# A change to a kernel

A Trainium2 kernel in raw Bass. Each change is traced through the code before it is run; then its result is given, and at the end why.

## The inputs

The reference program's inputs, by name, type and shape:

~~~text
x: float32 [32, 128, 128]
ctx_1024: float32 [32, 77, 128]
mask_BxSxS2_ik0: int32 [32, 128, 77]
mask_1x1xSxS2_ik0: int32 [1, 1, 128, 77]
L0_xattn_Wq: float32 [128, 1024]
L0_xattn_Wk: float32 [128, 1024]
L0_xattn_Wv: float32 [128, 1024]
L0_xattn_Wo: float32 [1024, 128]
L0_ffn_kernel: float32 [128, 128]
L0_ffn_bias: float32 [128]
L0_ffn_a: float32 [128, 16]
L0_ffn_b: float32 [16, 128]
L1_xattn_Wq_w: float32 [128, 128]
L1_xattn_Wq_b: float32 [128]
L1_xattn_Wk_w: float32 [128, 128]
L1_xattn_Wk_b: float32 [128]
L1_xattn_Wv_w: float32 [128, 128]
L1_xattn_Wv_b: float32 [128]
L1_xattn_Wo_w: float32 [128, 128]
L1_xattn_Wo_b: float32 [128]
L1_ffn_w_gate: float32 [512, 128]
L1_ffn_w_up: float32 [512, 128]
L1_ffn_w_down: float32 [128, 512]
~~~

## The kernel

This version passes the check below. Parts that the changes do not touch are left out, as marked.

~~~python
import math
from contextlib import ExitStack
import numpy as np
import concourse.bass as bass
from concourse import mybir
ALU = mybir.AluOpType
ACT = mybir.ActivationFunctionType
F32 = mybir.dt.float32
BF16 = mybir.dt.bfloat16
F32R = mybir.dt.float32r
I32 = mybir.dt.int32
AX = mybir.AxisListType.X
R_ADD = bass.bass_isa.ReduceOp.add
R_MAX = bass.bass_isa.ReduceOp.max
B, S, D, KL = 32, 128, 128, 77
PAIRS = B // 2
# ... lines 17 to 19 left out
FF = 512
EPS = 1e-5
MASKED = -float(2 ** 30)
MAGIC = 1.5 * 2.0 ** 23
# ... lines 24 to 64 left out
class Steps:
    def __init__(self, engine, sem):
        self.engine, self.sem, self.n, self.base = engine, sem, 0, 0
    def did(self, instruction):
        self.n += 1
        return instruction.then_inc(self.sem, 1)
    def wait(self):
        self.engine.wait_ge(self.sem, self.base + self.n)
    def link(self, instruction):
        self.did(instruction)
        self.wait()
    def enter(self, i, first, per):
        self.before, self.per = self.n, per
# ... lines 78 to 82 left out
    sb = lambda name, shape, dt: ctx.enter_context(nc.sbuf_tensor(name, shape, dt))
# ... lines 84 to 103 left out
class FfnWeights:
    def __init__(self, nc, ctx, t):
        sb = lambda name, shape, dt: ctx.enter_context(nc.sbuf_tensor("f0_" + name, shape, dt))
# ... lines 107 to 109 left out
        self.row_max, self.turned, self.lora_sbuf, self.lora_done, self.ready = (
            ctx.enter_context(nc.semaphore("f0_" + n))
            for n in ("row_max", "turned", "lora_sbuf", "lora_done", "w_ready"))
    def row_maxima(self, dve):
        dve.wait_ge(self.t["later_in"], self.t["later_all"])
        self.nc.vector.tensor_reduce(self.w_max[:], self.t["f0"]["w"][:], AX, ALU.max,
                                     apply_absolute_value=True).then_inc(self.row_max, 1)
    def quantise(self, dve, steps, bank):
# ... lines 118 to 121 left out
        steps.wait()
# ... lines 123 to 127 left out
    def add_lora(self, dve, steps, bank):
        w = self.t["f0"]["w"]
        steps.wait()
        dve.wait_ge(self.lora_done, 1)
        self.nc.vector.tensor_tensor(w[:], bank[:, 2 * D:3 * D], w[:], ALU.add).then_inc(self.ready, 1)
    def turn(self, pe, bank):
        tensor, ident = self.nc.tensor, self.t["ident"]
        pe.wait_ge(self.row_max, 1)
        tensor.transpose(bank[:, 0:D], self.w_max[:].broadcast_to([D, D]), ident[:])
        tensor.transpose(bank[0:16, D:2 * D], self.t["f0"]["lora_a"][:], ident[:]).then_inc(self.turned, 1)
# ... lines 138 to 141 left out
class Layer1Start:
    def __init__(self, nc, ctx, t):
        sb = lambda name, shape, dt: ctx.enter_context(nc.sbuf_tensor("s1_" + name, shape, dt))
        sem = lambda name: ctx.enter_context(nc.semaphore("s1_" + name))
# ... lines 146 to 149 left out
        self.st6, self.mv = sb("st6", [S, 2, 6], F32), sb("mv", [S, 2, 2], F32)
        self.var, self.rstd = sb("var", [S, 2], F32), sb("rstd", [S, 2], F32)
        self.xhat = sb("xhat", [S, 2, D], F32)
        self.masks_ready, self.stats_ready, self.rstd_ready, self.xhat_ready, self.bias_added, self.turned = (
            sem(n) for n in ("masks_ready", "stats_ready", "rstd_ready", "xhat_ready", "bias_added", "turned"))
    def masks(self, dve, steps):
        vector, am, kept = self.nc.vector, self.am, self.kept
        dve.wait_ge(self.t["later_in"], self.t["later_all"])
        steps.link(vector.memset(am[:], 0.0))
        steps.did(vector.memset(self.ampad[:], MASKED))
        steps.link(vector.tensor_scalar(am[:, 0:KL], self.t["a1"]["mask"][:], 0.0, MASKED, ALU.is_equal, ALU.mult))
        steps.did(vector.tensor_copy(self.ampad[:, 0:KL], am[:, 0:KL]))
        steps.link(vector.tensor_reduce(kept[:], am[:, 0:KL], AX, ALU.max))
        steps.link(vector.tensor_scalar(kept[:], kept[:], -1.0, float(np.float32(1) / np.sqrt(np.float32(DK1))),
                                        ALU.is_ge, ALU.mult))
        vector.tensor_scalar(self.kept_row[:], self.t["ident"][:], 0.0, kept[:, 0:1], ALU.mult, ALU.add).then_inc(
            self.masks_ready, 1)
    def statistics(self, steps, p):
        vector = self.nc.vector
        for j in range(2):
            steps.did(vector.bn_stats(self.st6[:, j, :], self.t["x"][:, 2 * p + j, :]))
        steps.wait()
        steps.did(vector.memset(self.var[:], EPS))
        for j in range(2):
            steps.did(vector.bn_aggr(self.mv[:, j, :], self.st6[:, j, :]))
        steps.wait()
        vector.tensor_scalar(self.var[:], self.mv[:, :, 1], EPS, None, ALU.add).then_inc(self.stats_ready, 1)
    def deviation(self, pool, p):
        pool.wait_ge(self.stats_ready, p + 1)
        self.nc.gpsimd.tensor_tensor(self.rstd[:], self.var[:], self.t["minus_half"][:, 0:2], ALU.pow).then_inc(
            self.rstd_ready, 1)
    def rows(self, dve, steps, p):
        dve.wait_ge(self.rstd_ready, p + 1)
        dve.wait_ge(self.turned, p)
        for j in range(2):
            last = self.nc.vector.tensor_scalar(self.xhat[:, j, :], self.t["x"][:, 2 * p + j, :], self.mv[:, j, 0:1],
                                                self.rstd[:, j:j + 1], ALU.subtract, ALU.mult)
            if j == 0:
                steps.did(last)
        last.then_inc(self.xhat_ready, 1)
    def bias(self, pool, p, bias, ready):
        pool.wait_ge(*ready)
        pool.wait_ge(self.xhat_ready, p + 1)
        rows = self.t["x"][:, bass.ds(2 * p, 2), :]
        self.nc.gpsimd.tensor_tensor(rows, rows, bias[:].broadcast_to([S, 2, D]), ALU.add).then_inc(self.bias_added, 1)
class LastFfnFront:
    G = 4
    def __init__(self, nc, ctx, t):
        sb = lambda name, shape, dt: ctx.enter_context(nc.sbuf_tensor("f1_" + name, shape, dt))
        sem = lambda name: ctx.enter_context(nc.semaphore("f1_" + name))
        G, NC = self.G, FF // 128
        self.nc, self.t, self.w_in = nc, t, t["f1"]
        self.w_q = [sb(n, [128, NC, 128], BF16) for n in ("wg_q", "wu_q", "wd_q")]
        self.wT = [sb(n, [128, NC, 128], BF16) for n in ("wgT", "wuT", "wdT")]
        self.w_abs, self.w_mean, self.w_inv = (sb(n, [128, 3], F32) for n in ("w_abs", "w_mean", "w_inv"))
        self.down_step = sb("down_step", [128, 1], F32)
        self.plus_magic, self.minus_magic = sb("plus_magic", [128, 1, 1], F32), sb("minus_magic", [128, 1], F32)
        self.st6, self.mv = sb("st6", [S, G, 6], F32), sb("mv", [S, G, 2], F32)
        self.var, self.rstd = sb("var", [S, G], F32), sb("rstd", [S, G, 1], F32)
        self.xhat = sb("xhat", [S, G, D], F32)
# ... lines 210 to 215 stand in the diff
            sem(n) for n in ("stats_ready", "rstd_ready", "scale_ready", "xt_ready", "x_turned", "xqT_ready", "steps_ready"))
    def weight_sum(self, dve, steps, n):
        dve.wait_ge(self.t["later_in"], self.t["later_all"])
        last = self.nc.vector.tensor_reduce(self.w_abs[:, n:n + 1], self.w_in[n][:].rearrange("p c d -> p (c d)"), AX,
                                            ALU.add, apply_absolute_value=True)
        if n < 2:
            steps.did(last)
        else:
            last.then_inc(self.w_sums, 1)
    def magic(self, pool):
        self.nc.gpsimd.memset(self.plus_magic[:], MAGIC).then_inc(self.magic_set, 1)
        self.nc.gpsimd.memset(self.minus_magic[:], -MAGIC).then_inc(self.magic_set, 1)
# ... lines 228 to 233 left out
    def weight_steps(self, dve, steps, bank):
        vector = self.nc.vector
        dve.wait_ge(self.w_means, 1)
        vector.tensor_reduce(self.w_mean[:], bank[:, 0:3 * D].rearrange("p (n d) -> p n d", d=D), AX,
                             ALU.add).then_inc(self.means_read, 1)
        dve.wait_ge(self.means_read, 1)
        steps.link(vector.tensor_scalar(self.w_mean[:], self.w_mean[:], 1.0 / (FF * D), 1e-5, ALU.mult, ALU.max))
        steps.did(vector.tensor_scalar(self.down_step[:], self.w_mean[:, 2:3], 1.0 / 127.0, None, ALU.mult))
        steps.link(vector.reciprocal(self.w_inv[:], self.w_mean[:]))
    def quantise_weight(self, steps, n):
        vector, w = self.nc.vector, self.w_in[n]
        steps.link(vector.tensor_scalar(w[:], w[:], self.w_inv[:, n:n + 1], MAGIC, ALU.mult, ALU.add))
        steps.link(vector.tensor_scalar(w[:], w[:], MAGIC, 1.0, ALU.subtract, ALU.min))
# ... lines 247 to 259 left out
    def gather(self, steps, g, some):
        for j in some:
            steps.did(self.nc.vector.bn_stats(self.st6[:, j, :], self.t["x"][:, self.G * g + j, :]))
    def aggregate(self, steps):
        vector = self.nc.vector
        steps.wait()
        steps.did(vector.memset(self.var[:], EPS))
        for j in range(self.G):
            steps.did(vector.bn_aggr(self.mv[:, j, :], self.st6[:, j, :]))
    def variances(self, steps):
        vector = self.nc.vector
        steps.wait()
        vector.tensor_scalar(self.var[:], self.mv[:, :, 1], EPS, None, ALU.add).then_inc(self.stats_ready, 1)
    def inverse_deviation(self, pool, g):
        pool.wait_ge(self.stats_ready, g + 1)
        self.nc.gpsimd.tensor_tensor(self.rstd[:, :, 0], self.var[:], self.t["minus_half"][:, 0:self.G], ALU.pow).then_inc(
            self.rstd_ready, 1)
    def normalised_rows(self, dve, steps, g):
        dve.wait_ge(self.rstd_ready, g + 1)
        if not isinstance(g, int) or g > 0:
            dve.wait_ge(self.xt_ready, g)
        for j in range(self.G):
            steps.did(self.nc.vector.tensor_scalar(self.xhat[:, j, :], self.t["x"][:, self.G * g + j, :], self.mv[:, j, 0:1],
                                                   self.rstd[:, j, :], ALU.subtract, ALU.mult))
    def row_maxima(self, steps):
        steps.wait()
        steps.did(self.nc.vector.tensor_reduce(self.x_max[:], self.xhat[:], AX, ALU.max, apply_absolute_value=True))
    def row_steps(self, steps, g):
        vector = self.nc.vector
        steps.wait()
        steps.link(vector.tensor_scalar(self.step[:], self.x_max[:], 1e-5, 1.0 / 127.0, ALU.max, ALU.mult))
        vector.reciprocal(self.x_scale[:, :, 0], self.step[:]).then_inc(self.scale_ready, 1)
        steps.did(vector.tensor_copy(self.x_step[:, bass.ds(self.G * g, self.G)], self.step[:]))
    def weighted_steps(self, steps, lo, hi):
        vector, part = self.nc.vector, slice(lo, hi)
        steps.wait()
        vector.tensor_scalar(self.g_step[:, part], self.x_step[:, part], self.w_mean[:, 0:1], None, ALU.mult)
        vector.tensor_scalar(self.u_step[:, part], self.x_step[:, part], self.w_mean[:, 1:2], None,
                             ALU.mult).then_inc(self.steps_ready, 1)
    def round_rows(self, act, g, some):
        act.wait_ge(self.scale_ready, g + 1)
        for j in some:
            last = self.nc.scalar.activation(self.xt[:, j, :], self.xhat[:, j, :], ACT.Identity, bias=self.plus_magic[:, 0, :],
                                             scale=self.x_scale[:, j, :])
        if j == self.G - 1:
            last.then_inc(self.xt_ready, 1)
    def rows(self, pe, g, bank):
        pe.wait_ge(self.xt_ready, g + 1)
# ... lines 308 to 310 left out
    def rows_in(self, act, g, bank):
        act.wait_ge(self.x_turned, g + 1)
        self.nc.scalar.activation(self.xqT[:, bass.ds(self.G * g, self.G), :], bank[:].rearrange("p (j s) -> p j s", s=S),
                                  ACT.Identity, bias=self.minus_magic[:, 0:1]).then_inc(self.xqT_ready, 1)
def layer0_attention(nc, ctx, t):
    sb = lambda name, shape, dt: ctx.enter_context(nc.sbuf_tensor("a0_" + name, shape, dt))
    sem = lambda name: ctx.enter_context(nc.semaphore("a0_" + name))
# ... lines 318 to 325 left out
    xhat = sb("xhat", [S, 2, D], F32)
# ... lines 327 to 346 left out
    mv = sb("mv", [S, 2, 2], F32)
    kept = sb("kept", [S, 2], F32)
    var = sb("var", [S, 2], F32)
    rstd = sb("rstd", [S, 2], F32)
    scale = sb("scale", [S, 2], F32)
# ... lines 352 to 355 left out
    bank = t["bank"]
    pa, ps, po = bank[0:2], bank[2:5], bank[5:8]
    first_weights_in, weights_in, inputs_in = sem("first_weights_in"), sem("weights_in"), [sem(f"inputs_in{i}") for i in range(2)]
    WEIGHTS = 16 * 4
    x_first_in, x_in = sem("x_first_in"), sem("x_in")
    setup = sem("setup")
    stats_ready, rstd_ready, xhat_ready = sem("stats_ready"), sem("rstd_ready"), sem("xhat_ready")
    a_full, a_free = [sem(f"a_full{i}") for i in range(2)], [sem(f"a_free{i}") for i in range(2)]
    s_full, s_free = [sem(f"s_full{i}") for i in range(3)], [sem(f"s_free{i}") for i in range(3)]
    values_full, normalised, turned_full, turned_in, out_full, out_added = (
        sem(n) for n in ("values_full", "normalised", "turned_full", "turned_in", "out_full", "out_added"))
    roped, k_roped, cast_done, half_done = sem("roped"), sem("k_roped"), sem("cast_done"), sem("half_done")
    weights_split, values_split, hi_ready, ctx_ready = (sem(n) for n in ("weights_split", "values_split", "hi_ready", "ctx_ready"))
    dve_step, pool_step = sem("dve_step"), sem("pool_step")
# ... lines 370 to 388 left out
    def pairs_loop(engine, slot, steps=None, per=0):
# ... lines 390 to 415 left out
    def sync(sp, second):
        def load(p, P):
            sp.dma_start(ctx_in[P][:], t["ctx"][bass.ds(2 * p, 2)].rearrange("b k d -> k b d")).then_inc(inputs_in[P], 16)
            sp.dma_start(mask_in[P][:], t["mask0"][bass.ds(2 * p, 2)].rearrange("b s k -> s b k")).then_inc(inputs_in[P], 16)
        load(0, 0)
        for dst, src in ((wq[:], t["Wq0"]), (rope[:], t["c_rope"])):
            sp.dma_start(dst, src).then_inc(first_weights_in, 16)
        for dst, src in ((wk[:], t["Wk0"]), (wv[:], t["Wv0"]), (wo[:], t["Wo0"].rearrange("(t p) n -> p t n", p=128)), (fold_w[:], t["c_fold0"])):
            sp.dma_start(dst, src).then_inc(weights_in, 16)
        load(1, 1)
        for i in range(1, X_CHUNKS):
            sp.dma_start(*x_chunk(i)).then_inc(x_in, 16)
        for dst, src in t["later_loads"]:
            sp.dma_start(dst, src).then_inc(t["later_in"], 16)
# ... lines 430 to 432 left out
        def load_next(p, P):
            if isinstance(p, int) and p + 2 >= PAIRS:
                return
            sp.wait_ge(a_free[0], a_count(p, TURN) + 1)
            load(p + 2, P)
        pairs_loop(sp, slot)
    def gpsimd(pool, second):
        steps = Steps(pool, pool_step)
# ... lines 441 to 445 left out
        def pre(p):
            pool.wait_ge(stats_ready, p + 1)
            nc.gpsimd.tensor_tensor(rstd[:], var[:], t["minus_half"][:, 0:2], ALU.pow).then_inc(rstd_ready, 1)
        def rope_turn(p, P, k):
# ... lines 450 to 453 left out
            nc.gpsimd.tensor_tensor(qr[P][:, 2 * k:2 * k + 2, :, :].rearrange("p t j s -> p (t j) s"), sv, tv,
                                    ALU.add).then_inc(roped, 1)
        def rope_keys(p, P, k):
# ... lines 457 to 461 left out
            nc.gpsimd.tensor_tensor(kr[P][:, lo:hi, :, :].rearrange("p t j s -> p (t j s)"), k_straight[k % 2][:, 0:n * KL],
                                    k_turned[k % 2][:, 0:n * KL], ALU.add).then_inc(k_roped, 1)
# ... lines 464 to 483 left out
    def vector(dve, second):
        steps = Steps(dve, dve_step)
        def masks(p, P):
            dve.wait_ge(inputs_in[P], 32 * (p // 2) + 32 if isinstance(p, int) else (p - P) * 16 + 32)
            steps.link(nc.vector.tensor_scalar(am[P][:, :, 0:KL], mask_in[P][:], 0.0, MASKED, ALU.is_equal, ALU.mult))
            steps.did(nc.vector.tensor_reduce(kept[:], am[P][:, :, 0:KL], AX, ALU.max))
        def statistics(p):
            for j in range(2):
                steps.did(nc.vector.bn_stats(st6[:, j, :], x[:, 2 * p + j, :]))
            steps.wait()
# ... lines 494 to 496 left out
            steps.wait()
            nc.vector.tensor_scalar(var[:], mv[:, :, 1], EPS, None, ALU.add).then_inc(stats_ready, 1)
        def normalised_rows(p):
            steps.wait()
            dve.wait_ge(rstd_ready, p + 1)
            for j in range(2):
                steps.did(nc.vector.tensor_scalar(scale[:, j:j + 1], kept[:, j:j + 1], -1.0, rstd[:, j:j + 1],
                                                  ALU.is_ge, ALU.mult))
            steps.wait()
            for j in range(2):
                last = nc.vector.tensor_scalar(xhat[:, j, :], x[:, 2 * p + j, :], mv[:, j, 0:1], scale[:, j:j + 1],
                                               ALU.subtract, ALU.mult)
                if j == 0:
                    steps.did(last)
            last.then_inc(xhat_ready, 1)
        def split_turned(p, P):
            dve.wait_ge(hi_ready, p + 1)
            nc.vector.tensor_tensor(xT_lo[:], pa[0][:, 0:2 * S], xT_hi[:].bitcast(F32), ALU.subtract).then_inc(a_free[0], 1)
            nc.vector.tensor_tensor(ctxT_lo[P][:], ctxT[:], ctxT_hi[P][:].bitcast(F32), ALU.subtract).then_inc(ctx_ready, 1)
# ... lines 516 to 537 left out
        def rope_last_keys(p, P):
# ... lines 539 to 550 left out
            nc.vector.tensor_tensor(kr[P][:, lo:hi, :, :].rearrange("p t j s -> p (t j s)"), pv,
                                    k_straight[0][:, 0:n * KL], ALU.subtract).then_inc(a_free[bk], 1)
        def maxima(b, P, j):
            for m in range(3):
# ... lines 555 to 561 left out
                nc.vector.tensor_reduce(rows, ps[bk][:, 0:n * KL].rearrange("p (h k) -> p h k", k=KL),
                                        AX, ALU.max).then_inc(s_free[bk], 1)
        def normalise(b):
# ... lines 565 to 567 left out
            nc.vector.tensor_tensor(out_n[:, 0:12, :].rearrange("p (r h) d -> p r h d", r=2), pv[:, :, :, 0:DK0],
                                    rec[:, 0:12, :].rearrange("p (r h) a -> p r h a", r=2).broadcast_to([S, 2, 6, DK0]),
                                    ALU.mult).then_inc(normalised, 1)
# ... lines 571 to 573 left out
            nc.vector.tensor_tensor(out_n[:, 12:16, :], pv[:, :, 0:DK0], rec[:, 12:16, :].broadcast_to([S, 4, DK0]),
                                    ALU.mult).then_inc(normalised, 1)
        def residual(b):
            dve.wait_ge(out_full, b + 1)
            nc.vector.tensor_tensor(x[:, b, :], po[2][:, 0:D], x[:, b, :], ALU.add).then_inc(out_added, 1)
# ... lines 579 to 584 left out
        nc.vector.tensor_tensor(wq_lo[:], wq[:], wq_hi[:].bitcast(F32), ALU.subtract).then_inc(weights_split, 1)
# ... lines 586 to 590 left out
        nc.vector.tensor_tensor(wv_lo[:], wv[:], wv_hi[:].bitcast(F32), ALU.subtract).then_inc(values_split, 1)
# ... lines 592 to 744 left out
    def tensor(pe, second):
        def transposes(p, P):
            pe.wait_ge(xhat_ready, p + 1)
# ... lines 748 to 866 left out
        def slot(b, p, P, j, more):
            first = isinstance(b, int) and b == 0
            if j == 0:
# ... lines 870 to 872 left out
                if last_pair(p):
                    pe.wait_ge(a_free[0], 6 * PAIRS)
# ... lines 875 to 928 left out
def layer1_attention(nc, ctx, t):
    sb = lambda name, shape, dt: ctx.enter_context(nc.sbuf_tensor("a1_" + name, shape, dt))
    sem = lambda name: ctx.enter_context(nc.semaphore("a1_" + name))
    x, bank = t["x"], t["bank"]
# ... lines 933 to 937 left out
    kept_all, xhat = part(spent["wq"], 0, [128, 2, S]), part(spent["wq"], 256, [S, 2, D])
# ... lines 939 to 951 left out
    st6, mv = sb("st6", [S, 2, 6], F32), sb("mv", [S, 2, 2], F32)
    var, rstd = sb("var", [S, 2], F32), sb("rstd", [S, 2], F32)
    w0, bias0, ffn_ready = t["f0"]["w"], t["f0"]["bias"], t["ffn_weights"].ready
# ... lines 955 to 957 left out
    inputs_in = [sem(f"inputs_in{i}") for i in range(2)]
    setup, mask_turned, fold_set = (sem(n) for n in ("setup", "mask_turned", "fold_set"))
    stats_ready, rstd_ready, xhat_ready, bias_added = (sem(n) for n in ("stats_ready", "rstd_ready", "xhat_ready", "bias_added"))
    a_turned, qk_full, values_full = sem("a_turned"), sem("qk_full"), sem("values_full")
    turned_in, ctx_repeated, q_ready, k_ready, vals_in = (
        sem(n) for n in ("turned_in", "ctx_repeated", "q_ready", "k_ready", "vals_in"))
    x_full, s_full, s_free = ([sem(f"{n}{i}") for i in range(3)] for n in ("x_full", "s_full", "s_free"))
    m_full, fold_ready, maxima_ready, half_done = sem("m_full"), sem("fold_ready"), sem("maxima_ready"), sem("half_done")
    vals_ready = sem("vals_ready")
    keys_ready, cast_done = [sem(f"keys_ready{j}") for j in range(2)], [sem(f"cast_done{j}") for j in range(2)]
    o_full, o_free = [sem(f"o_full{i}") for i in range(2)], [sem(f"o_free{i}") for i in range(2)]
    dve_step, pool_step = sem("dve_step"), sem("pool_step")
    t["second_free"] = o_free
    f_xT_ready, f_product, f_done = (sem(n) for n in ("f_xT_ready", "f_product", "f_done"))
# ... lines 972 to 979 left out
    def pairs_loop(engine, slot, steps=None, per=0):
# ... lines 981 to 983 left out
        with engine.Fori(2, PAIRS // 2 - 1) as i:
# ... lines 985 to 989 left out
        if steps:
            steps.leave(PAIRS // 2 - 3)
        for p in (PAIRS - 2, PAIRS - 1):
            for j in range(2):
                slot(2 * p + j, p, p % 2, j, p < PAIRS - 1, p // 2 - 1, p // 2 - 2)
    def more_pre(p):
        return not (isinstance(p, int) and p + 2 >= PAIRS)
    def pair(p, n):
        return isinstance(p, int) and p == n
    def spread(engine, P, j):
        engine.tensor_tensor(
            keys[P][:, j, 0:512].rearrange("p (h k) -> p h k", k=KM),
            k1[:, j:j + 1, 0:KM].broadcast_to([D, 8, KM]),
            BLK.rearrange("p (h a) -> p h a", a=1).broadcast_to([D, 8, KM]), ALU.mult)
        return engine.tensor_tensor(
            keys[P][:, j, 512:640].rearrange("p (h k) -> p h k", k=RPAD)[:, :, 0:KR],
            k1[:, j:j + 1, KM:KL].broadcast_to([D, 8, KR]),
# ... lines 1007 to 1012 stand in the diff
        def load(p, P):
            sp.dma_start(ctx_in[P][:], t["ctx"][bass.ds(2 * p, 2)].rearrange("b k d -> k b d")).then_inc(inputs_in[P], 16)
        def slot(b, p, P, j, more, g, prev):
            if j == 0 and more and not (isinstance(p, int) and p + 2 >= PAIRS):
                sp.wait_ge(turned_in, p + 1)
                load(p + 2, P)
        sp.wait_ge(masks_ready, 1)
        load(0, 0)
        load(1, 1)
        pairs_loop(sp, slot)
        yield
    def gpsimd(pool, third):
        steps = Steps(pool, pool_step)
# ... lines 1026 to 1037 left out
        def deviation(p):
            pool.wait_ge(stats_ready, p + 1)
            nc.gpsimd.tensor_tensor(rstd[:], var[:], t["minus_half"][:, 0:2], ALU.pow).then_inc(rstd_ready, 1)
        def out_bias(p):
            pool.wait_ge(setup, 3)
            pool.wait_ge(xhat_ready, p + 1)
            rows = x[:, bass.ds(2 * p, 2), :]
            nc.gpsimd.tensor_tensor(rows, rows, bo[:].broadcast_to([S, 2, D]), ALU.add).then_inc(bias_added, 1)
# ... lines 1046 to 1049 left out
        def spread_values(p, P):
            pool.wait_ge(vals_in, p + 1)
            for j in range(2):
                steps.did(nc.gpsimd.tensor_tensor(
                    vals[P][:, j, 0, :, 0:DK1].rearrange("p (t e) d -> p t e d", e=2),
                    vtmp[:, j, 0, :].rearrange("p (t e d) -> p t e d", e=2, d=DK1),
                    HALF.rearrange("p (a e b) -> p a e b", a=1, b=1).broadcast_to([128, 8, 2, DK1]), ALU.mult))
                last = nc.gpsimd.tensor_tensor(
                    vals[P][:, j, 1, :, 0:DK1].rearrange("p (r h) d -> p r h d", r=2),
                    vtmp[:, j, 1, :].rearrange("p (r h d) -> p r h d", r=2, d=DK1),
                    EIGHTH.rearrange("p (a h b) -> p a h b", a=1, b=1).broadcast_to([128, 2, 8, DK1]), ALU.mult)
                last.then_inc(vals_ready, 1)
        def ffn_bias(p):
            start.bias(pool, p, bias0, (setup, 3))
# ... lines 1064 to 1072 left out
        def slot(b, p, P, j, more, g, prev):
            if turn(P, j, g, 2):
                front.inverse_deviation(pool, g)
# ... lines 1076 to 1086 left out
        yield
    def vector(dve, third):
        steps = Steps(dve, dve_step)
        def statistics(p):
            dve.wait_ge(fold_set, 1)
            dve.wait_ge(f_done, p + 1)
            for j in range(2):
                steps.did(nc.vector.bn_stats(st6[:, j, :], x[:, 2 * p + j, :]))
            steps.wait()
            steps.did(nc.vector.memset(var[:], EPS))
            for j in range(2):
                steps.did(nc.vector.bn_aggr(mv[:, j, :], st6[:, j, :]))
            steps.wait()
            nc.vector.tensor_scalar(var[:], mv[:, :, 1], EPS, None, ALU.add).then_inc(stats_ready, 1)
        def normalised_rows(p):
            dve.wait_ge(rstd_ready, p + 1)
            dve.wait_ge(turned_in, p)
            for j in range(2):
                last = nc.vector.tensor_scalar(xhat[:, j, :], x[:, 2 * p + j, :], mv[:, j, 0:1], rstd[:, j:j + 1],
                                               ALU.subtract, ALU.mult)
                if j == 0:
                    steps.did(last)
            last.then_inc(xhat_ready, 1)
        def queries(p, P):
            dve.wait_ge(k_ready, p + 1)
            nc.vector.scalar_tensor_tensor(q1[P][:], pa[:, 0:2 * S].rearrange("p (j s) -> p j s", s=S), bq[:, 0:1],
                                           kept_all[:], ALU.add, ALU.mult).then_inc(q_ready, 1)
        def maxima(b):
            for i in (1, 0):
                dve.wait_ge(x_full[i], b + 1)
                steps.did(nc.vector.tensor_reduce(max_m[:, 8 * i:8 * i + 8],
                                                  px[i][:].rearrange("p (h k) -> p h k", k=KM), AX, ALU.max))
            dve.wait_ge(x_full[2], b + 1)
            steps.link(nc.vector.tensor_reduce(max_r[:], pr[:, 0:256].rearrange("p (h k) -> p h k", k=RPAD), AX, ALU.max))
            nc.vector.tensor_tensor(row_max, max_m[:], max_r[:], ALU.max).then_inc(maxima_ready, 1)
        def normalise(b):
            dve.wait_ge(o_full[0], b + 1)
            pv = po[:, 0:H1 * (DK1 + 1)].rearrange("p (h d) -> p h d", d=DK1 + 1)
            steps.link(nc.vector.reciprocal(rec[:], pv[:, :, DK1:]))
            nc.vector.tensor_tensor(out_n[:], pv[:, :, 0:DK1], rec[:].broadcast_to([S, H1, DK1]),
                                    ALU.mult).then_inc(o_free[0], 1)
        def residual(b):
            dve.wait_ge(o_full[1], 2 * b + 2)
            nc.vector.tensor_tensor(x[:, b, :], PROJECTED, x[:, b, :], ALU.add).then_inc(o_free[1], 1)
        def ffn_residual(p):
            dve.wait_ge(f_product, p + 1)
            dve.wait_ge(start.bias_added, p + 1)
            rows = x[:, bass.ds(2 * p, 2), :]
            nc.vector.tensor_tensor(rows, pm[:, 0:2 * D].rearrange("p (j d) -> p j d", d=D), rows, ALU.add).then_inc(f_done, 1)
        dve.wait_ge(mask_turned, 1)
        steps.did(nc.vector.tensor_copy(fold[:], pm[:].bitcast(BF16)[0:FOLD, 0:S]))
        steps.did(nc.vector.tensor_copy(kept_all[:], pm[:, 128:128 + 2 * S].rearrange("p (j s) -> p j s", s=S)))
        nc.vector.tensor_tensor(bo[:, 0, :], pm[:, 384:384 + D], bo[:, 0, :], ALU.add).then_inc(fold_set, 1)
        steps.wait()
        yield
# ... lines 1142 to 1144 left out
        yield
        normalised_rows(0)
        start.rows(dve, steps, 1)
        yield
# ... lines 1149 to 1151 left out
        yield
        maxima(0)
        yield
        normalised_rows(1)
        def slot(b, p, P, j, more, g, prev):
            first = isinstance(b, int) and b == 0
            if not first:
                normalise(b - 1)
            if j == 0 and more_pre(p):
                start.statistics(steps, p + 2)
            if j == 1 and more_pre(p):
                ffn_residual(p + 2)
                statistics(p + 2)
            if turn(P, j, g, 0):
                front.gather(steps, g, (0, 1, 2))
            if turn(P, j, g, 1):
                front.gather(steps, g, (3,))
# ... lines 1169 to 1176 stand in the diff
                start.rows(dve, steps, p + 2)
            if pair(p, 0):
                for n in (0, 1) if j == 0 else (2,):
                    front.weight_sum(dve, steps, n)
            if pair(p, 1) and j == 0:
                front.weight_steps(dve, steps, pm)
            if pair(p, PAIRS - 2):
                front.quantise_weight(steps, j)
            if pair(p, PAIRS - 1) and j == 0:
                front.quantise_weight(steps, 2)
            if pair(p, PAIRS - 1) and j == 1:
                front.weighted_steps(steps, 0, B - 2 * front.G)
            if not first:
                dve.wait_ge(bias_added, p + j)
                residual(b - 1)
            if j == 1 and more_pre(p):
                normalised_rows(p + 2)
            if turn(P, j, g, 1):
# ... lines 1195 to 1200 stand in the diff
        normalise(B - 1)
        next(third)
        residual(B - 1)
    def scalar(act, third):
        def transposed(p, P):
            act.wait_ge(a_turned, p + 1)
            nc.scalar.copy(xT[:], pa[:, 0:2 * S])
            nc.scalar.copy(ctxT[:], pa[:, 2 * S:2 * S + 2 * KL]).then_inc(turned_in, 1)
        def repeat_context(p):
# ... lines 1210 to 1213 left out
        def keys_in(p):
            act.wait_ge(qk_full, p + 1)
            act.wait_ge(keys_ready[1], p)
            nc.scalar.activation(k1[:], pa[:, 2 * S:2 * S + 2 * KL].rearrange("p (j k) -> p j k", k=KL), ACT.Identity,
                                 bias=bk[:, 0:1]).then_inc(k_ready, 1)
# ... lines 1219 to 1247 left out
        yield
# ... lines 1249 to 1254 left out
        yield
        values_in(0)
        cast_keys(0, 0, 1)
        def slot(b, p, P, j, more, g, prev):
            first = isinstance(b, int) and b == 0
# ... lines 1260 to 1271 left out
                    keys_in(p + 1)
                    repeat_context(p + 1)
                    cast_queries(p + 1, 1 - P)
            if turn(P, j, prev, 1):
                front.round_rows(act, prev, (0, 1))
            if j == 1 and more:
                values_in(p + 1)
            if turn(P, j, prev, 1):
# ... lines 1280 to 1292 stand in the diff
        turned_out(B - 1)
    def tensor(pe, third):
        def transposes(p, P):
            pe.wait_ge(xhat_ready, p + 1)
            pe.wait_ge(inputs_in[P], 16 * (p // 2) + 16 if isinstance(p, int) else (p - P) * 8 + 16)
            pe.wait_ge(vals_in, p)
            for j in range(2):
                nc.tensor.transpose(pa[:, j * S:(j + 1) * S], xhat[:, j, :], t["ident"][:])
# ... lines 1301 to 1394 left out
        def ffn_turn(p):
            pe.wait_ge(start.xhat_ready, p + 1)
            pe.wait_ge(f_done, p)
            for j in range(2):
                last = nc.tensor.transpose(pm[:, j * S:(j + 1) * S], start.xhat[:, j, :], t["ident"][:])
# ... lines 1400 to 1406 left out
        pe.wait_ge(first_free[1], 6 * PAIRS)
# ... lines 1408 to 1411 left out
        yield
        pe.wait_ge(fold_set, 1)
        ffn_turn(0)
        yield
        pe.wait_ge(ffn_ready, 1)
        ffn_project(0)
        yield
        pe.wait_ge(first_free[0], 6 * PAIRS)
        transposes(0, 0)
        ffn_turn(1)
        yield
        queries_keys(0)
        ffn_project(1)
        yield
        values_rows(0)
        yield
        pe.wait_ge(setup, 11)
        score_maxima(0, 0, 0, 0, True)
        yield
        turn_maxima(0)
        def slot(b, p, P, j, more, g, prev):
            first = isinstance(b, int) and b == 0
# ... lines 1434 to 1452 left out
                values_rows(p + 1)
            if pair(p, PAIRS - 1) and j == 0:
                pe.wait_ge(front.xqT_ready, PAIRS // 2 - 2)
                front.turn_weight(pe, 0, pm)
                front.turn_weight(pe, 1, pa)
            if pair(p, PAIRS - 1) and j == 1:
                front.turn_weight(pe, 2, pa)
            values(b, p, P, j)
# ... lines 1461 to 1467 stand in the diff
                ffn_project(p + 2)
            if j == 0 or more:
                turn_maxima(b + 1)
        pairs_loop(pe, slot)
        next(third)
        turn_out(B - 1)
        out_projection(B - 1)
    return dict(sync=sync, gpsimd=gpsimd, vector=vector, scalar=scalar, tensor=tensor)
def layer1_ffn(nc, ctx, t):
    sb = lambda name, shape, dt: ctx.enter_context(nc.sbuf_tensor("f1_" + name, shape, dt))
    sem = lambda name: ctx.enter_context(nc.semaphore("f1_" + name))
    x, bank = t["x"], t["bank"]
    G = 4
    TURNS, UNITS = B // G, B // 2
    NC = FF // 128
    front = t["front"]
    wT, g_step, u_step, xqT = front.wT, front.g_step, front.u_step, front.xqT
    down_step, plus_magic, minus_magic = front.down_step, front.plus_magic, front.minus_magic
    LAST = TURNS - 1
    spent = t["spent"]
# ... lines 1488 to 1512 stand in the diff
        def hidden(u, e):
            h = u % 2
            dve.wait_ge(silu_ready, 2 * u + e + 1)
            dve.wait_ge(up_full, 2 * u + e + 1)
            nc.vector.scalar_tensor_tensor(hid[h][:, e, :], pU[e][:], u_step[:, 2 * u + e:2 * u + e + 1],
                                           silu[:, e, :], ALU.mult, ALU.mult).then_inc(h_free, 1)
# ... lines 1519 to 1540 stand in the diff
                residual(u - 1)
            if u == 0:
                front.row_steps(steps, LAST - 1)
                dve.wait_ge(t["second_free"][1], 2 * B)
                front.gather(steps, LAST, range(G))
            if u + 1 < UNITS:
                hidden(u + 1, 0)
            if u == 0:
                front.aggregate(steps)
            if u + 1 < UNITS:
                hidden(u + 1, 1)
# ... lines 1552 to 1568 stand in the diff
                nc.scalar.activation(silu[:, e, :], pG[e][:], ACT.Silu,
                                     scale=g_step[:, 2 * u + e:2 * u + e + 1]).then_inc(silu_ready, 1)
# ... lines 1571 to 1595 stand in the diff
    def tensor(pe):
        def gate_up(u, e):
            if u == 0:
                pe.wait_ge(front.xqT_ready, LAST - 1)
                pe.wait_ge(front.w_ready, 3)
            elif u >= UNITS - 4:
                pe.wait_ge(front.xqT_ready, u // 2 + 1)
            if u > 0:
                pe.wait_ge(h_free, 2 * (u - 1) + e + 1)
            nc.tensor.matmul(pG[e][:], xqT[:, 2 * u + e, :], wT[0][:].rearrange("p c d -> p (c d)"),
                             start=True, stop=True).then_inc(gate_full, 1)
            nc.tensor.matmul(pU[e][:], xqT[:, 2 * u + e, :], wT[1][:].rearrange("p c d -> p (c d)"),
# ... lines 1608 to 1614 stand in the diff
                    last = nc.tensor.transpose(pH[e][:, S * c:S * c + S], ht[:, e, S * c:S * c + S], t["ident"][:])
                last.then_inc(h_turned, 1)
        def down(u):
            for e in range(2):
                pe.wait_ge(hqT_ready, 2 * u + e + 1)
                if u == 0:
                    pe.wait_ge(t["second_free"][1], 2 * B)
# ... lines 1622 to 1628 stand in the diff
            gate_up(0, e)
        yield
        for u in range(UNITS):
            if u + 1 < UNITS:
                gate_up(u + 1, 0)
            if u > 0:
                down(u - 1)
            if u + 1 < UNITS:
                gate_up(u + 1, 1)
            if u in (2, 6):
                front.rows(pe, LAST - 1 + u // 6, pX)
            turn_hidden(u)
        down(UNITS - 1)
    return dict(sync=sync, gpsimd=gpsimd, vector=vector, scalar=scalar, tensor=tensor)
def build(nc, t):
    with ExitStack() as top:
        sb = lambda name, shape, dt: top.enter_context(nc.sbuf_tensor(name, shape, dt))
# ... lines 1646 to 1651 left out
        single.append(top.enter_context(nc.psum_tensor("bank7", [128, 512], F32)))
        t["bank"] = [*single[0:5], t["bank56"][:, 0:512], t["bank56"][:, 512:1024], single[5]]
        t["ids_in"] = top.enter_context(nc.semaphore("ids_in"))
        t["x_out"] = top.enter_context(nc.semaphore("x_out"))
# ... lines 1656 to 1669 left out
        def _(sp):
            program(sp, "sync")
# ... lines 1672 to 1705 left out
~~~

## The check

Each version is built for the chip and then run in the instruction-level simulator with its race detector on. The run must end, and the outputs must be finite and agree with the reference within bounds. A version can fail by a data race, a semaphore race, a deadlock, NaN or inf, wrong values, a read of memory that it has not written, or a refusal by the build. The simulator fills memory that was never written with NaN and refuses most reads of bytes that still belong to an earlier tile.

## Change 1, to the kernel above

~~~diff
--- before.py
+++ after.py
@@ -210,6 +210,7 @@
         self.x_max, self.step, self.x_scale = sb("x_max", [S, G], F32), sb("step", [S, G], F32), sb("x_scale", [S, G, 1], F32)
         self.x_step, self.g_step, self.u_step = (sb(n, [S, B], F32) for n in ("x_step", "g_step", "u_step"))
         self.xt = sb("xt", [S, G, D], F32)
+        self.first_silu = sb("first_silu", [128, 1], F32)
         self.magic_set, self.w_sums, self.w_means, self.means_read, self.w_quant, self.w_turned, self.w_ready = (
             sem(n) for n in ("magic_set", "w_sums", "w_means", "means_read", "w_quant", "w_turned", "w_ready"))
         self.stats_ready, self.rstd_ready, self.scale_ready, self.xt_ready, self.x_turned, self.xqT_ready, self.steps_ready = (
@@ -1007,6 +1008,9 @@
             BLK.rearrange("p (h a) -> p h a", a=1).broadcast_to([D, 8, KR]), ALU.mult)
     def turn(P, j, g, at):
         return 2 * P + j == at and not (isinstance(g, int) and g < 0)
+    def back(P, j, prev):
+        last = isinstance(prev, int) and prev == PAIRS // 2 - 3
+        return turn(P, j, prev, 1 if last else 3)
     front = t["front"]
     front.xqT = t["spent"]["qb"][:].rearrange("p (b s) -> p b s", s=S)
     def sync(sp, third):
@@ -1169,8 +1173,6 @@
                 front.aggregate(steps)
             if turn(P, j, g, 2):
                 front.normalised_rows(dve, steps, g)
-            if turn(P, j, g, 3):
-                front.row_maxima(steps)
             if turn(P, j, prev, 0):
                 front.row_steps(steps, prev)
             if j == 0 and more_pre(p):
@@ -1195,6 +1197,8 @@
                 front.variances(steps)
             if j == 0 or more:
                 maxima(b + 1)
+            if turn(P, j, g, 3):
+                front.row_maxima(steps)
             if j == 0 and more:
                 queries(p + 1, 1 - P)
         pairs_loop(dve, slot, steps, 56)
@@ -1280,13 +1284,14 @@
                 front.round_rows(act, prev, (2, 3))
             if j == 1 and more:
                 cast_keys(p + 1, 1 - P, 1)
-            if turn(P, j, prev, 1):
+            if back(P, j, prev):
                 front.rows_in(act, prev, pm)
             if pair(p, PAIRS - 1) and j == 0:
                 front.copy_weight(act, 0, pm)
                 front.copy_weight(act, 1, pa)
             if pair(p, PAIRS - 1) and j == 1:
                 front.copy_weight(act, 2, pa)
+                nc.scalar.activation(front.first_silu[:], front.minus_magic[:], ACT.Silu)
         act.wait_ge(front.magic_set, 2)
         pairs_loop(act, slot)
         next(third)
@@ -1461,7 +1466,7 @@
             if pair(p, 0) and j == 1:
                 pe.wait_ge(f_done, 3)
                 front.turn_sums(pe, pm)
-            if turn(P, j, prev, 1):
+            if back(P, j, prev):
                 pe.wait_ge(f_done, p + 3 if more_pre(p) else PAIRS)
                 front.rows(pe, prev, pm)
             if j == 0 and more_pre(p):
@@ -1488,25 +1493,61 @@
     hid = [part(spent[n], 0, [S, 2, FF]) for n in ("out_n", "oTn")]
     silu, ht = part(spent["qr1"], 0, [S, 2, FF]), part(spent["qr1"], 1024, [S, 2, FF])
     hqT = part(spent["kr1"], 0, [128, 2, NC, S], BF16)
-    h_max, h_step = sb("h_max", [S, 2], F32), sb("h_step", [S, 2], F32)
+    h_max, h_step = [sb(f"h_max{i}", [S, 2], F32) for i in range(2)], sb("h_step", [S, 2], F32)
+    xhat_ready = sem("xhat_ready")
     h_scale = [sb(f"h_scale{i}", [S, 2], F32) for i in range(2)]
     d_step = [sb(f"d_step{i}", [S, 2], F32) for i in range(2)]
     dve_step, pool_step = sem("dve_step"), sem("pool_step")
-    gate_full, up_full, silu_ready, h_free, hid_scaled, ht_ready, h_turned, hqT_ready, y_full, y_free = (
-        sem(n) for n in ("gate_full", "up_full", "silu_ready", "h_free", "hid_scaled", "ht_ready", "h_turned",
+    ht_ready, d_ready = [sem(f"ht_ready{e}") for e in range(2)], sem("d_ready")
+    gate_full, up_full, silu_ready, h_free, hid_scaled, h_turned, hqT_ready, y_full, y_free = (
+        sem(n) for n in ("gate_full", "up_full", "silu_ready", "h_free", "hid_scaled", "h_turned",
                          "hqT_ready", "y_full", "y_free"))
     pX, pU, pG, pH, pY = bank[0], (bank[1], bank[4]), bank[2:4], bank[5:7], bank[7]
+    def product(u, e):
+        return pX[:, 0:D] if (u, e) == (UNITS - 1, 1) else pY[:, D * e:D * e + D]
     def sync(sp):
-        def store(g):
-            sp.wait_ge(y_free, G * g + G)
-            sp.dma_start(t["out"][bass.ds(G * g, G)].rearrange("b s d -> s b d"),
-                         x[:, bass.ds(G * g, G), :]).then_inc(t["x_out"], 16)
-        with sp.Fori(0, TURNS) as g:
-            store(g)
-        sp.wait_ge(t["x_out"], 16 * TURNS)
+        def store(u):
+            sp.wait_ge(y_free, 2 * u + 2)
+            sp.dma_start(t["out"][bass.ds(2 * u, 2)].rearrange("b s d -> s b d"),
+                         x[:, bass.ds(2 * u, 2), :]).then_inc(t["x_out"], 16)
+        with sp.Fori(0, UNITS) as u:
+            store(u)
+        sp.wait_ge(t["x_out"], 16 * UNITS)
         yield
     def gpsimd(pool):
-        front.inverse_deviation(pool, LAST)
+        def round_hidden(u):
+            h = u % 2
+            pool.wait_ge(hid_scaled, u + 1)
+            if u > 0:
+                pool.wait_ge(h_turned, 2 * u)
+            nc.gpsimd.tensor_scalar(ht[:, 1, :], hid[h][:, 1, :], h_scale[h][:, 1:2], MAGIC, ALU.mult,
+                                    ALU.add).then_inc(ht_ready[1], 1)
+        def down_steps(u):
+            h = u % 2
+            nc.gpsimd.tensor_scalar(d_step[h][:], h_max[h][:], 1e-5, down_step[:, 0:1], ALU.max, ALU.mult).then_inc(d_ready, 1)
+        def normalised_rows():
+            pool.wait_ge(front.rstd_ready, LAST + 1)
+            pool.wait_ge(front.xt_ready, LAST)
+            for j in range(G):
+                last = nc.gpsimd.tensor_scalar(front.xhat[:, j, :], x[:, G * LAST + j, :], front.mv[:, j, 0:1],
+                                               front.rstd[:, j, :], ALU.subtract, ALU.mult)
+            last.then_inc(xhat_ready, 1)
+        def round_rows(g):
+            pool.wait_ge(front.scale_ready, g + 1)
+            for j in range(G):
+                last = nc.gpsimd.tensor_scalar(front.xt[:, j, :], front.xhat[:, j, :], front.x_scale[:, j, :], MAGIC,
+                                               ALU.mult, ALU.add)
+            last.then_inc(front.xt_ready, 1)
+        for u in range(UNITS):
+            round_hidden(u)
+            down_steps(u)
+            if u == 0:
+                round_rows(LAST - 1)
+            if u == 1:
+                front.inverse_deviation(pool, LAST)
+                normalised_rows()
+            if u == 3:
+                round_rows(LAST)
         yield
     def vector(dve):
         steps = Steps(dve, dve_step)
@@ -1519,22 +1560,23 @@
         def hidden_steps(u):
             h = u % 2
             dve.wait_ge(h_free, 2 * u + 2)
-            steps.did(nc.vector.tensor_reduce(h_max[:], hid[h][:], AX, ALU.max, apply_absolute_value=True))
-            steps.wait()
-            steps.did(nc.vector.tensor_scalar(d_step[h][:], h_max[:], 1e-5, down_step[:, 0:1], ALU.max, ALU.mult))
-            steps.did(nc.vector.tensor_scalar(h_step[:], h_max[:], 1e-5, 1.0 / 127.0, ALU.max, ALU.mult))
-            steps.wait()
+            if u > 1:
+                dve.wait_ge(d_ready, u - 1)
+            steps.link(nc.vector.tensor_reduce(h_max[h][:], hid[h][:], AX, ALU.max, apply_absolute_value=True))
+            steps.link(nc.vector.tensor_scalar(h_step[:], h_max[h][:], 1e-5, 1.0 / 127.0, ALU.max, ALU.mult))
             nc.vector.reciprocal(h_scale[h][:], h_step[:]).then_inc(hid_scaled, 1)
         def residual(u):
             h = u % 2
-            dve.wait_ge(y_full, 2 * u + 2)
+            dve.wait_ge(d_ready, u + 1)
             for e in range(2):
-                nc.vector.scalar_tensor_tensor(x[:, 2 * u + e, :], pY[:, D * e:D * e + D], d_step[h][:, e:e + 1],
+                if e == 0 or u == UNITS - 1:
+                    dve.wait_ge(y_full, 2 * u + (1 if u == UNITS - 1 else 2) + e)
+                nc.vector.scalar_tensor_tensor(x[:, 2 * u + e, :], product(u, e), d_step[h][:, e:e + 1],
                                                x[:, 2 * u + e, :], ALU.mult, ALU.add).then_inc(y_free, 1)
         dve.wait_ge(front.steps_ready, 1)
-        for e in range(2):
-            hidden(0, e)
-        yield
+        hidden(0, 0)
+        yield
+        hidden(0, 1)
         for u in range(UNITS):
             hidden_steps(u)
             if u > 0:
@@ -1552,17 +1594,16 @@
             if u == 0:
                 front.variances(steps)
             if u == 2:
-                front.normalised_rows(dve, steps, LAST)
+                dve.wait_ge(xhat_ready, 1)
+                front.row_maxima(steps)
             if u == 3:
-                front.row_maxima(steps)
+                front.row_steps(steps, LAST)
             if u == 4:
-                front.row_steps(steps, LAST)
-            if u == 5:
                 front.weighted_steps(steps, B - 2 * G, B)
         residual(UNITS - 1)
     def scalar(act):
-        def gate(u):
-            for e in range(2):
+        def gate(u, es=(0, 1)):
+            for e in es:
                 if u > 0:
                     act.wait_ge(h_free, 2 * (u - 1) + e + 1)
                 act.wait_ge(gate_full, 2 * u + e + 1)
@@ -1571,25 +1612,23 @@
         def round_hidden(u):
             h = u % 2
             act.wait_ge(hid_scaled, u + 1)
-            for e in range(2):
-                nc.scalar.activation(ht[:, e, :], hid[h][:, e, :], ACT.Identity, bias=plus_magic[:, 0, :],
-                                     scale=h_scale[h][:, e:e + 1]).then_inc(ht_ready, 1)
+            nc.scalar.activation(ht[:, 0, :], hid[h][:, 0, :], ACT.Identity, bias=plus_magic[:, 0, :],
+                                 scale=h_scale[h][:, 0:1]).then_inc(ht_ready[0], 1)
         def hidden_in(u):
             for e in range(2):
                 act.wait_ge(h_turned, 2 * u + e + 1)
                 nc.scalar.activation(hqT[:, e], pH[e][:].rearrange("p (c s) -> p c s", s=S), ACT.Identity,
                                      bias=minus_magic[:, 0:1]).then_inc(hqT_ready, 1)
         act.wait_ge(front.steps_ready, 1)
-        gate(0)
-        yield
+        gate(0, (0,))
+        yield
+        gate(0, (1,))
         for u in range(UNITS):
             if u + 1 == UNITS - 4:
                 act.wait_ge(front.steps_ready, 2)
             if u + 1 < UNITS:
                 gate(u + 1)
             round_hidden(u)
-            if u in (1, 5):
-                front.round_rows(act, LAST - 1 + u // 5, range(G))
             if u in (2, 6):
                 front.rows_in(act, LAST - 1 + u // 6, pX)
             hidden_in(u)
@@ -1608,7 +1647,7 @@
                              start=True, stop=True).then_inc(up_full, 1)
         def turn_hidden(u):
             for e in range(2):
-                pe.wait_ge(ht_ready, 2 * u + e + 1)
+                pe.wait_ge(ht_ready[e], u + 1)
                 if u > 0:
                     pe.wait_ge(hqT_ready, 2 * (u - 1) + e + 1)
                 for c in range(NC):
@@ -1622,7 +1661,7 @@
                 elif e == 0:
                     pe.wait_ge(y_free, 2 * u)
                 for c in range(NC):
-                    last = nc.tensor.matmul(pY[:, D * e:D * e + D], hqT[:, e, c, :],
+                    last = nc.tensor.matmul(product(u, e), hqT[:, e, c, :],
                                             wT[2][:, c, :], start=c == 0, stop=c == NC - 1)
                 last.then_inc(y_full, 1)
         for e in range(2):
~~~

### Trace

**Step 1, the hunks in order.**
- `first_silu`: new SBUF, [128, 1] F32.
- `back(P, j, prev)`: slot selector, at 1 when prev is the int 5, else at 3.
- Layer 1 DVE: `row_maxima` moves from before `row_steps` to after `maxima(b + 1)`.
- Layer 1 ACT and PE: `rows_in` and `rows` (bank `pm`) use `back`; a Silu writes `first_silu`.
- FFN names: two `h_max`, two `ht_ready`, `d_ready`, `xhat_ready`; `product` puts (15, 1) in `pX`.
- SP: 16 two-row stores.
- Pool: takes half of `ht`, `d_step`, the last `xhat`, and the last two `xt`.
- DVE: `hidden(0, 1)` after the yield; new waits; LAST work at u = 2, 3, 4.
- ACT: `gate` split; rounds only e = 0; no `round_rows`.
- PE: waits `ht_ready[e]`, `down` uses `product`.

**Step 2, `back`.** Does every group still get exactly one trip? The loop runs i = 2..6, and the tail passes `p // 2 - 2`, which is 5 at p = 14 and 15. Negative integers are stopped by `turn`. For prev = 5 the slot is p = 14, j = 1; for loop values it is P = 1, j = 1. PE and ACT call the same function, so counts match. At p = 15, j = 0 PE waits `xqT_ready` for 6, and groups 0..5 supply 6.

**Step 3, `xt` and `pm` with the later `rows`.** ACT rewrites `xt` at the next turn 1, after its own `rows_in`, which waited `x_turned`, so PE has finished reading. `rows` waits `f_done, p + 3`; DVE supplies that in `ffn_residual(p + 2)` early in the same slot, fed by `ffn_project` one slot earlier, so no cycle arises. Between rows(4) at p = 13 and rows(5) at p = 14, could PE overwrite `pm` before ACT reads it? rows(5) waits `xt_ready` 6, which ACT raises after rows_in(4). For the next `ffn_turn` after a loop trip, the ordering against `rows_in` rests partly on left-out lines; the slot code printed is the same for both P, so the move shows no lost edge.

**Step 4, the moved `row_maxima`.** In the last slot (p = 15, j = 1) it now follows `weighted_steps`, whose `steps.wait()` used to cover it. The next reader of `x_max` is `row_steps(LAST - 1)` in the FFN, whose `Steps` object counts a different semaphore. Is the read unprotected? The Trainium skill, on the VectorE page, says same-engine order does not make a read after write safe. After `pairs_loop` comes `normalise(B - 1)`, with `steps.link(nc.vector.reciprocal(rec[:], ...))` on attention's `steps`; its wait includes the `row_maxima` count. That closes it. The per-iteration count of 56 is unchanged, since one `did` only moved. `mv`, read by `normalised_rows(p + 2)`, is covered by the second wait in `statistics`.

**Step 5, the early Silu.** Its input `minus_magic` is written by Pool and `act.wait_ge(front.magic_set, 2)` precedes the loop. The input is about -1.26e7, whose Silu is zero in the limit; nothing reads the result.

**Step 6, the split first unit.** ACT does gate (0,0), yields through `turned_out(B - 1)`, then gate (0,1). DVE `hidden(0, 0)` needs `silu_ready` 1 and `up_full` 1, both issued before the yields. DVE then does `residual(B - 1)`, whose producers do not wait for e = 1. PE issued both gate products earlier, so the attention tail was already unable to reuse their banks before the `pU` reads. For `pG[1]`, the destinations of the tail are in left-out lines, but `down` waiting `second_free[1]` before `pY` points to bank 7 for the projection.

**Step 7, `h_max`, `d_step`, `h_scale`.** Trip u = 0: DVE links h_max[0] and h_step, then raises hid_scaled to 1. Pool waits 1, rounds e = 1, computes d_step[0], d_ready 1. Trip u = 2: DVE waits d_ready 1 before rewriting h_max[0]. Could Pool rewrite d_step[0] under residual(0)? down_steps(2) follows hid_scaled 3, which DVE raises after residual(0) in trip 1; VectorE is strict FIFO. `residual(0)` waits d_ready 1. For h_scale and hid, residual(u - 2) waited `y_full`, which follows both `ht_ready` halves. Last trip: residual(15) needs d_ready 16, and Pool makes 16.

**Step 8, the `ht` halves.** Pool waits `h_turned` 2u before rewriting e = 1: at u = 1, two transposes sets are done. ACT rewrites e = 0 after `hidden_in(u - 1)`, which waited the same. Each `ht_ready[e]` has one incrementing engine and PE waits u + 1.

**Step 9, groups 6 and 7 on Pool.** LAST is 7.
- u = 0: round_rows(6) waits scale_ready 7, raised by DVE's row_steps(6) in trip 0. `xt` was read by rows(5); that chain runs x_turned, xqT_ready, gate_full, silu, hid_scaled to Pool.
- u = 1: inverse_deviation waits stats_ready 8 from `variances` in trip 0; normalised_rows waits rstd_ready 8 and xt_ready 7, so `rstd` is ready and old `xhat` is read out.
- DVE at u = 2 waits xhat_ready 1, then reduces; u = 3 raises scale_ready 8.
- Pool u = 3: does round_rows(7) overwrite `xt` under PE's rows(6)? Pool's round_hidden(3) waited `h_turned` 6, which is turn_hidden(2), issued after rows(6); matmuls complete in program order, per the TensorE page of the Trainium skill.

`xt_ready` now has two incrementers, but ACT's six precede Pool's two through the chain above, and the waits for 6 or less are passed. PE at u = 6 waits 8.

**Step 10, deadlock.** DVE trip 2 waits Pool trip 1, which needs h_turned 2, hid_scaled 2 and stats_ready 8, all from DVE trips 0 and 1. Pool trip 3 waits DVE trip 3, which needs gate(4) from ACT and down(2) from PE; neither needs Pool beyond trip 2 (ht_ready[1] of 3). `steps_ready` 2 comes at u = 4, before ACT's wait at u = 11.

**Step 11, last unit and stores.** (15, 0) goes to `pY` after y_free 30; (15, 1) to bank 0, last read by rows_in(7) at u = 6. DVE waits 31 then 32, so it reads bank 7 while PE writes bank 0: no collision. SP waits 2u + 2 and reads rows 2u, 2u + 1, final by then; 16 × 16 matches the wait. Pool's reads of x[28..31] precede residual(14) through xhat_ready.

**Step 12, operands.** All Pool operands are SBUF F32 with [S, 1] scalars, none in PSUM. Multiply then add may round a tie differently from ACT's fused form, a one-step quantisation change. SBUF growth is a few bytes.

**Step 13, weighing.** No fault followed from the printed lines. The riskiest access is the cross-object read of `x_max`, closed by the link in `normalise(B - 1)`; next is Pool's second `xt` write, closed by `pool.wait_ge(h_turned, 2 * u)`. The forecast is a pass, with the left-out `pm` ordering as the residual doubt.

Verdict before the run: it passes the check (chance of passing: 83 in 100).

### Result

The version passed the check.

## Why change 1 passed

A near version failed with a data race:

~~~text
PsumBankConflict: PSUM bank conflict (core 0): PE WRITE(bank7) and the earlier DVE READ(bank7) both use PSUM bank 7, partitions 0-31, and nothing orders them: the earlier instruction is DVE instruction #1540 and engine PE is only synchronized with DVE instructions through #1539.
[cut]
~~~

From that version to this one:

~~~diff
--- before.py
+++ after.py
@@ -1504,4 +1504,6 @@
                          "hqT_ready", "y_full", "y_free"))
     pX, pU, pG, pH, pY = bank[0], (bank[1], bank[4]), bank[2:4], bank[5:7], bank[7]
+    def product(u, e):
+        return pX[:, 0:D] if (u, e) == (UNITS - 1, 1) else pY[:, D * e:D * e + D]
     def sync(sp):
         def store(u):
@@ -1570,5 +1572,5 @@
                 if e == 0 or u == UNITS - 1:
                     dve.wait_ge(y_full, 2 * u + (1 if u == UNITS - 1 else 2) + e)
-                nc.vector.scalar_tensor_tensor(x[:, 2 * u + e, :], pY[:, D * e:D * e + D], d_step[h][:, e:e + 1],
+                nc.vector.scalar_tensor_tensor(x[:, 2 * u + e, :], product(u, e), d_step[h][:, e:e + 1],
                                                x[:, 2 * u + e, :], ALU.mult, ALU.add).then_inc(y_free, 1)
         dve.wait_ge(front.steps_ready, 1)
@@ -1660,5 +1662,5 @@
                     pe.wait_ge(y_free, 2 * u)
                 for c in range(NC):
-                    last = nc.tensor.matmul(pY[:, D * e:D * e + D], hqT[:, e, c, :],
+                    last = nc.tensor.matmul(product(u, e), hqT[:, e, c, :],
                                             wT[2][:, c, :], start=c == 0, stop=c == NC - 1)
                 last.then_inc(y_full, 1)
~~~

The easiest place to break is the last unit. There `dve.wait_ge(y_full, 2 * u + (1 if u == UNITS - 1 else 2) + e)` lets DVE read product (15, 0) at `y_full` 31, while PE may still be computing (15, 1). For u < 15 the wait is 2u + 2 before either read, so PE has finished both products. PE itself waits for DVE's reads only at `elif e == 0: pe.wait_ge(y_free, 2 * u)`, that is 30; before e = 1 it waits for `hqT_ready` alone.

The line that keeps this right is `return pX[:, 0:D] if (u, e) == (UNITS - 1, 1) else pY[:, D * e:D * e + D]`. It puts the late write in bank 0 and the early read in bank 7. Bank 0 is free by then: `gate_up(14, e)` waits for `xqT_ready` 8, raised by the `rows_in` that last reads `pX`.

The near version wrote `pY` for both products. Its message names a PE write and an earlier DVE read of bank 7, with PE synchronized only through #1539. Likely #1540 is the e = 0 read of `residual(15)` and #1539 the last instruction of `residual(14)`, which brings `y_free` to 30. Different columns do not help: by the PSUM page, a collision goes by bank and quadrant.

On a chip. No chip run of this version is shown, and a pass in the simulator leaves that open.

The trace in hindsight. The forecast was right. Step 11 decided it: "so it reads bank 7 while PE writes bank 0: no collision". Its 30, 31 and 32 recount correctly. It left out an edge that frees bank 0 for PE, such as the `xqT_ready` wait for 8 in `gate_up`.

One clause of step 10 is false: `h_turned` 2 does not come from DVE trips 0 and 1; PE raises it in `turn_hidden(0)`, after `ht_ready[0]` from ACT and `ht_ready[1]` from Pool trip 0. Pool's needs only `hid_scaled` 1; ACT's also stands behind `gate(1)`, whose `h_free` 2 comes from DVE's `hidden(0, 1)` and whose `gate_full` 4 comes from PE's `gate_up(1, 1)` ahead of `turn_hidden(0)`, so no cycle arises and the step's conclusion stands. Step 13 ranked `x_max` as the riskiest access, whereas the near run points to bank 7.

Step 3 rested partly on left-out lines for `pm`, and step 6 guessed the projection's bank. The pass shows only that the checker found no fault at either; it does not show which bank the projection uses.

To carry over. When a change lets the consumer start on the first of two products in a shared PSUM bank, check that the producer's second write goes to another bank or quadrant, or waits for that read; disjoint columns are not enough.
